# A change to a kernel

A Trainium2 kernel in raw Bass. Each change is traced through the code before it is run; then its result is given, and at the end why.

## The inputs

From the reference program:

~~~python
kernel_name = 'mk_cond_resid_d4_seqx_r4_8e9143'
~~~

The reference program's inputs, by name, type and shape:

~~~text
x: float32 [16, 256, 256]
itok_B_0_7: int32 [16]
condB_zX: float32 [16]
condB_zY: float32 [16]
condB_zR: float32 [16]
fside_BxSxS_0: float32 [16, 256, 256]
itok_B_18_1004: int32 [16]
itok_B_0_2: int32 [16]
L0_cond_weight: float32 [8, 256, 256]
L0_cond_bias: float32 [8, 256]
L2_cond_Wq: float32 [256, 256]
L2_cond_bq: float32 [256]
L2_cond_Wk: float32 [256, 256]
L2_cond_bk: float32 [256]
L2_cond_Wv: float32 [256, 256]
L2_cond_bv: float32 [256]
L2_cond_Wo: float32 [256, 256]
L2_cond_bo: float32 [256]
L2_cond_b_prev: float32 [1, 1, 256]
L2_cond_b_self: float32 [1, 1, 256]
L3_cond_wi: float32 [5, 256, 1024]
L3_cond_wo: float32 [5, 1024, 256]
L3_cond_swi: float32 [2, 256, 1024]
L3_cond_swo: float32 [2, 1024, 256]
L3_cond_g1: float32 [768, 256]
L3_cond_g2: float32 [256, 3]
~~~

## The kernel

This version passes the check below. Parts that the changes do not touch are left out, as marked.

~~~python
from contextlib import ExitStack
import numpy as np
import concourse.bass as bass
from concourse import mybir
ALU = mybir.AluOpType
ACT = mybir.ActivationFunctionType
F32 = mybir.dt.float32
F32R = mybir.dt.float32r
BF16 = mybir.dt.bfloat16
F16 = mybir.dt.float16
I32 = mybir.dt.int32
AX_X = mybir.AxisListType.X
P = 128
B = 16
S = 256
D = 256
C = D // P
H = 16
DH = D // H
SCALE = 1.0 / DH ** 0.5
HALF = H // 2
F = 1024
FC = F // P
NE = 3
CHOSEN = 2
# ... lines 26 to 32 stand in the diff
ROWS_MAX = MASK_ROW + 1
# ... lines 34 to 60 stand in the diff
FAMILIES = {"S": H, "E": H, "m": 2, "x1": 1, "q": 1, "lap": 1, "ks": 1, "vs": 1, "kp": 1, "vp": 1, "self": 1}
ACT_FREES = ("E", "m", "q", "ks", "vs")
def family(name):
    if name in FAMILIES:
        return name, 0
    return (name[0], int(name[1:])) if name[0] in FAMILIES and name[1:].isdigit() else (None, 0)
RING = [x for x in PE_BODY if family(x)[0]]
# ... lines 68 to 76 stand in the diff
FIRST, LAST = 2, B
def in_turn(i, names):
    for name in names:
        if not isinstance(i, int) or 0 <= i - lag(name) < B:
# ... lines 81 to 90 stand in the diff
        return
    eng.wait_ge(sem, value)
def build(nc, x, side, seq_len, subject, label, z, w0, b0, wqkvo, vecs, wi, wo, swi, swo,
          g1, g2, consts, iota, out):
    with ExitStack() as ctx:
        def sb(name, shape, dt=F32):
            return ctx.enter_context(nc.sbuf_tensor(name, shape, dt))
        def bank(name):
            return ctx.enter_context(nc.psum_tensor(name, [P, 512], F32))
        def sem(name):
            return ctx.enter_context(nc.semaphore(name))
        exp_hi = sb("exp_hi", [P, NE, 2 * C * F], F32R)
        exp_lo = sb("exp_lo", [P, NE, 2 * C * F], F32R)
        raw = sb("raw", [P, C * F])
        lin_hi = sb("lin_hi", [P, 4, C * D], F32R)
        lin_lo = sb("lin_lo", [P, 4, C * D], F32R)
        gate1 = sb("gate1", [P, NE * C, D])
        gate2 = sb("gate2", [P, C, 3])
# ... lines 109 to 114 stand in the diff
        len_sb = sb("len_sb", [B, 1], I32)
        len_f = sb("len_f", [B, 1])
        subject_sb = sb("subject_sb", [1, B], I32)
        label_sb = sb("label_sb", [1, B], I32)
        x_raw = sb("x_raw", [P, C, S])
        s_raw = sb("s_raw", [P, C, S])
        w0_raw = sb("w0_raw", [P, C, D])
# ... lines 122 to 125 left out
        x1T = sb("x1T", [P, C, S])
        att = sb("att", [P, C, D])
# ... lines 128 to 136 left out
        react = sb("react", [P, C, S])
        beside = sb("beside", [P, C, S])
        v_rest = beside
# ... lines 140 to 143 left out
        x3T = sb("x3T", [P, C, S])
        x3_hi = sb("x3_hi", [P, C, S], F32R)
        x3_lo = sb("x3_lo", [P, C, S], F32R)
# ... lines 147 to 154 stand in the diff
        p_self = sb("p_self", [P, C, H])
        m_parts = sb("m_parts", [P, C, 2, 3 * HALF], BF16)
        m_rest = sb("m_rest", [P, C, HALF])
        max_rows = sb("max_rows", [3 * HALF, S], BF16)
        mask_rows = max_rows[0:B, :]
        prob = sb("prob", [P, NPROB, 2 * S])
# ... lines 161 to 174 stand in the diff
        pv_bank = [pv[:, t, :] for t in range(C)]
        hid_bank = [bank("hid0"), bank("hid1")]
        out_bank = [bank("out0"), bank("out1")]
        choice_in = sem("choice_in")
        consts_in = sem("consts_in")
        gate_in = sem("gate_in")
# ... lines 181 to 184 left out
        rows_set = sem("rows_set")
        lin_hi_done = sem("lin_hi_done")
        lin_split = sem("lin_split")
        x_in = sem("x_in")
# ... lines 189 to 195 stand in the diff
        q_part_done = sem("q_part_done")
        q_rest_done = sem("q_rest_done")
# ... lines 198 to 203 left out
        in_split = sem("in_split")
# ... lines 205 to 208 left out
        x2_hi = sem("x2_hi")
        q_split = sem("q_split")
# ... lines 211 to 216 stand in the diff
        k_placed = sem("k_placed")
        mask_placed = sem("mask_placed")
# ... lines 219 to 226 left out
        prob_split_dve = sem("prob_split_dve")
        prob_split_pool = sem("prob_split_pool")
        pv_done = sem("pv_done")
# ... lines 230 to 238 left out
        w_split = sem("w_split")
# ... lines 240 to 244 left out
        e_out_done = sem("e_out_done")
# ... lines 246 to 252 left out
        chosen_added = sem("chosen_added")
# ... lines 254 to 263 left out
        def wait_filled(eng, i, name):
            kind, n = family(name)
            wait(eng, filled[kind], FAMILIES[kind], i, n + 1)
        def wait_freed(eng, i, name):
# ... lines 268 to 286 stand in the diff
        def expert_w(part, e):
            w_in = part[:, e, 0:C * F].rearrange("p (k f) -> p k f", k=C)
            w_out = part[:, e, C * F:2 * C * F].rearrange("p (f d) -> p f d", d=D)
# ... lines 290 to 292 left out
        def _(sp):
            def load_x(b):
                sp.dma_start(x_raw[:, :, :], x[bass.ds(b, 1)].rearrange("o (c p) t -> p (o c) t", p=P)).then_inc(x_in, 16)
            def load_s(b):
                sp.dma_start(s_raw[:, :, :], side[bass.ds(b, 1)].rearrange("o (c p) t -> p (o c) t", p=P)).then_inc(s_in, 16)
            def chooser(row, b, count):
                return sp.value_load(row[0:1, bass.ds(b, 1)], min_val=0, max_val=count - 1)
            def load_w0(who):
                sp.dma_start(w0_raw[:, :, :], w0[bass.ds(who, 1)].rearrange("o (k p) f -> p (o k) f", p=P)).then_inc(w0_in, 16)
            def load_small(b, who):
# ... lines 303 to 313 stand in the diff
                    sp.dma_start(raw[:, at], swi[e, half * P:(half + 1) * P]).then_inc(shared_in[half], 16)
                else:
                    chunks = F // 2
                    sp.dma_start(raw[:, at].rearrange("p (f d) -> p f d", d=D),
                                 swo[e, half * chunks:(half + 1) * chunks].rearrange("(f p) d -> p f d", p=P)).then_inc(shared_in[half], 16)
            def place(rows, bands, parts, n, done):
                for band, part in enumerate(bands):
# ... lines 321 to 339 stand in the diff
                    sp.dma_start(k_rows[MASK_ROW:MASK_ROW + 1, :, :],
                                 mask_dram[bass.ds(i, 1), :].unsqueeze(1).to_broadcast([1, H, S])).then_inc(mask_placed, 16)
                    place(q_rows, Q_BANDS, q_parts, 0, q_placed)
                    place(q_rows, Q_BANDS, q_parts, 1, q_placed)
                    place(q_rows, Q_BANDS, q_parts, 2, q_placed)
                    wait(sp, k_part_done, 2 * C, i, 2 * C)
                    place(k_rows, K_BANDS, k_parts, 0, k_placed)
                    place(k_rows, K_BANDS, k_parts, 1, k_placed)
# ... lines 348 to 350 left out
                elif name in ("m0", "m1"):
                    half = int(name[1])
                    wait_freed(sp, i, name)
                    sp.dma_start(q_rows[ROWS_MAX:ROWS_EXP, half * HALF:(half + 1) * HALF, :], max_rows[:, :]).then_inc(max_placed, 16)
                elif name == "wi_load":
# ... lines 356 to 365 stand in the diff
            sp.dma_start(subject_sb[:, :], subject).then_inc(choice_in, 16)
            load_x(0)
# ... lines 368 to 393 left out
            for i in range(FIRST):
                for name, seq in in_turn(i, SP_FIRST):
                    if name in SP_BODY:
                        stage(name, seq)
                    if seq == 0 and name in SHARED_AT[1:-1]:
                        n = SHARED_AT.index(name) + 1
                        sp.wait_ge(w_split, n - 1)
                        load_shared(n)
            with sp.Fori(FIRST, LAST) as i:
                for name, seq in in_turn(i, SP_BODY):
                    stage(name, seq)
# ... lines 405 to 414 stand in the diff
            def product(acc, w_hi, w_lo, a_hi, a_lo, first, last):
                nc.tensor.matmul(acc, w_hi, a_hi, start=first, stop=False)
                nc.tensor.matmul(acc, w_hi, a_lo, start=False, stop=False)
# ... lines 418 to 439 left out
            def open_bank(i, name):
                u, turn = RING.index(name), i + lag(name)
                while True:
# ... lines 443 to 448 left out
                        break
                    if turn < 0:
# ... lines 451 to 474 stand in the diff
                    for h in range(H - BEHIND, H):
                        attend(i, h)
                    return
                psum = open_bank(i, name)
                if name == "x1":
                    wait(pe, in_split, 3, i, 2)
# ... lines 481 to 486 left out
                elif name == "lap":
                    wait(pe, x1_split, 1, i, 1)
                    for c in range(C):
                        acc, beside_c = psum[:, c * S:(c + 1) * S], lap_mats[:, c * P:(c + 1) * P]
# ... lines 491 to 514 left out
                elif name in ("m0", "m1"):
                    half = int(name[1])
# ... lines 517 to 530 left out
            def hidden(s, j):
# ... lines 532 to 542 left out
                for f in range(2):
                    at = (2 * (s % STEPS) + f) * P
# ... lines 545 to 563 left out
            def rest(name, j):
                if name == "aT":
                    wait(pe, att_done, 1, j, 1)
                    wait(pe, half_done, 1, j, 1)
                    transposed(pv_bank[0], att).then_inc(att_turned, 1)
# ... lines 569 to 571 left out
                elif name[0] == "H":
                    hidden(int(name[1:]), j)
# ... lines 574 to 585 stand in the diff
                    for c in range(C):
                        last = nc.tensor.matmul(out_bank[0][:, 0:3], gate_h[:, c, :], gate2[:, c, :],
# ... lines 588 to 591 left out
            def bias_products():
                pe.wait_ge(lin_in, 64)
                pe.wait_ge(consts_in, 16 * 6)
                for c in range(C):
                    for k in range(C):
                        at = k * D + c * P
                        nc.tensor.matmul(pv_bank[0][:, c:c + 1], raw[:, at:at + P], vec[:, k, B_SELF:B_SELF + 1],
                                         start=(k == 0), stop=(k == C - 1))
                for c in range(C):
                    for k in range(C):
                        at = C * D + k * D + c * P
# ... lines 603 to 632 left out
        def _(act):
            def front(name, i):
# ... lines 635 to 647 left out
                elif name == "ks":
# ... lines 649 to 652 left out
                    last.then_inc(freed["ks"], 1)
                elif name == "q":
# ... lines 655 to 657 left out
                    for c in range(C):
                        last = nc.scalar.activation(q_full[:, c, :], psum[:, c, :], ACT.Identity, bias=ebias[:, 0, c:c + 1])
# ... lines 660 to 666 stand in the diff
                    nc.scalar.activation(q_parts[1], q_rest[:, :, :], ACT.Copy).then_inc(q_part_done, 1)
                elif name == "x1_parts":
                    wait_freed(act, i, "x1")
                    nc.scalar.activation(x_hi[:, :, :], x1T[:, :, :], ACT.Copy).then_inc(x1_hi, 1)
                elif name == "x2_parts":
                    wait_freed(act, i, "lap")
                    nc.scalar.activation(x_hi[:, :, :], react[:, :, :], ACT.Copy).then_inc(x2_hi, 1)
# ... lines 674 to 679 left out
                elif name == "kq":
                    wait_freed(act, i, "kp")
                    for c in range(C):
                        nc.scalar.activation(k_parts[1][:, c, :], k_rest[:, c, :], ACT.Copy).then_inc(k_part_done, 1)
                elif name == "vs":
# ... lines 685 to 687 left out
                    nc.scalar.activation(v_self[:, :, :], chunked(front_psum(name)), ACT.Copy).then_inc(freed["vs"], 1)
                elif name == "vp":
# ... lines 690 to 698 stand in the diff
                        last = nc.scalar.activation(x2b[:, c, :], react[:, c, :], ACT.Identity, bias=vec[:, c, BO:BO + 1])
                    last.then_inc(x2b_done, 1)
                elif name in ("m0", "m1"):
                    half = int(name[1])
                    heads = slice(half * HALF, (half + 1) * HALF)
                    wait_filled(act, i, name)
                    wait(act, max_placed, 16 * 2, i, 16 * half)
                    nc.scalar.activation(max_rows[:, :], front_psum(name)[0:3 * HALF, :].bitcast(BF16)[:, 0:S], ACT.Copy).then_inc(freed["m"], 1)
                    wait(act, d_self_done, 2, i, half + 1)
                    nc.scalar.activation(p_self[:, :, heads], d_self[:, :, heads], ACT.Exp, scale=SCALE).then_inc(p_self_done, 1)
# ... lines 709 to 721 stand in the diff
                    last.then_inc(freed["E"], 1)
            def shared_hi_part(n):
                to, at = shared_piece(n)
# ... lines 725 to 731 stand in the diff
                wait(act, step_done, LSTEPS, j, (e + 1) * STEPS)
                if e == 0:
# ... lines 734 to 736 left out
                last.then_inc(e_out_done, 1)
            def rest(name, j):
# ... lines 739 to 754 left out
                elif name == "logits":
                    wait(act, logits_read, 1, j, 1)
                    nc.scalar.activation(gate_s[:, 4:7], gate_s[:, 1:4], ACT.Exp).then_inc(gate_exp, 1)
# ... lines 758 to 763 stand in the diff
                        n = 9 + (e + 1) % NE
                        nc.scalar.activation(e_out[:, e, :, :], e_out[:, e, :, :], ACT.Copy, scale=gate_s[:, n:n + 1]).then_inc(scaled, 1)
# ... lines 766 to 784 left out
        def _(dve):
            link_sems = {"early": early_link, "attention": attention_link, "rest": rest_link}
# ... lines 787 to 791 left out
            def front(name, i):
                def linkf(ins):
                    link(ins, "early" if name in EARLY else "attention", i)
# ... lines 795 to 828 left out
                elif name == "kp":
# ... lines 830 to 833 left out
                    last.then_inc(freed["kp"], 1)
                elif name == "k3":
                    for c in range(C):
                        wait(dve, k_part_done, 2 * C, i, C + c + 1)
                        last = nc.vector.tensor_tensor(k_parts[2][:, c, :], k_rest[:, c, :], k_parts[1][:, c, :], ALU.subtract)
                    last.then_inc(k_split, 1)
                elif name == "vp":
# ... lines 841 to 849 stand in the diff
                    h = int(name[1:])
                    wait_filled(dve, i, name)
                    nc.vector.tensor_reduce(s_max[:, :, h:h + 1], psum, AX_X, ALU.max).then_inc(freed["S"], 1)
                    if h % HALF == HALF - 1:
                        half = h // HALF
                        heads = slice(half * HALF, (half + 1) * HALF)
                        own, top = s_self[:, :, heads], s_max[:, :, heads]
                        first, second, third = (m_parts[:, :, half, n * HALF:(n + 1) * HALF] for n in range(3))
                        wait_freed(dve, i, name)
                        nc.vector.scalar_tensor_tensor(top, top, 1.0, own, ALU.mult, ALU.max).then_inc(max_done, 1)
                        wait(dve, max_done, 2, i, half + 1)
                        linkf(nc.vector.tensor_scalar(first, top, -1.0, None, ALU.mult))
                        nc.vector.scalar_tensor_tensor(m_rest[:, :, :], top, -1.0, first, ALU.mult, ALU.subtract)
                        linkf(nc.vector.scalar_tensor_tensor(second, top, -1.0, first, ALU.mult, ALU.subtract))
                        nc.vector.scalar_tensor_tensor(third, m_rest[:, :, :], 1.0, second, ALU.mult, ALU.subtract).then_inc(max_split, 1)
                        nc.vector.scalar_tensor_tensor(d_self[:, :, heads], own, 1.0, top, ALU.mult, ALU.subtract).then_inc(d_self_done, 1)
# ... lines 866 to 875 stand in the diff
                    heads = slice(0, HALF)
                    for t in range(C):
                        sums = pv[:, t, 0:HALF * VW].rearrange("p (h w) -> p h w", w=VW)
                        nc.vector.tensor_reduce(att[:, t, 0:HALF * DH].rearrange("p (h d) -> p h d", d=DH),
                                                sums[:, :, 0:3 * DH].rearrange("p h (g d) -> p h d g", g=3), AX_X, ALU.add)
                    sums = pv[:, :, 0:HALF * VW].rearrange("p t (h w) -> p t h w", w=VW)
                    nc.vector.tensor_tensor(den[:, :, heads], sums[:, :, :, 3 * DH], p_self[:, :, heads], ALU.add).then_inc(pv_freed, 1)
                    wait(dve, pv_freed, 1, i, 1)
                    nc.vector.reciprocal(den[:, :, heads], den[:, :, heads]).then_inc(den_done, 1)
                elif name == "att":
                    wait(dve, pv_done, H, i, H)
# ... lines 887 to 899 stand in the diff
                    last.then_inc(att_done, 1)
            def rest(name, j):
                def linke(ins):
                    link(ins, "rest", j)
                if name == "aT":
                    wait(dve, att_hi_done, 1, j, 1)
                    psum = chunked(pv_bank[0])
                    for c in range(C):
                        last = nc.vector.scalar_tensor_tensor(ak_lo[:, c, :], psum[:, c, :], vec[:, c, BV:BV + 1],
                                                              ak_hi[:, c, :].bitcast(F32), ALU.add, ALU.subtract)
                    last.then_inc(att_split, 1)
# ... lines 911 to 921 stand in the diff
                    nc.vector.tensor_tensor(x3_lo[:, :, :], x3T[:, :, :], x3_hi[:, :, :].bitcast(F32), ALU.subtract).then_inc(x3_split, 1)
                elif name[0] == "H":
                    s = int(name[1:])
# ... lines 925 to 930 stand in the diff
                        last = nc.vector.tensor_scalar(gate_h[:, c, :], out_bank[c][:, S:S + 1].to_broadcast([P, P]), 0.0, None, ALU.max)
                    last.then_inc(gate_relu, 1)
                elif name == "logits":
# ... lines 934 to 952 left out
            def setup():
                dve.wait_ge(lin_in, 64)
                for n, w in enumerate(LIN_ORDER):
                    cols = slice(w * C * D, (w + 1) * C * D)
# ... lines 957 to 978 left out
        def _(pool):
            def split_shared(n):
                to, at = shared_piece(n)
                pool.wait_ge(shared_hi, n + 1)
                nc.gpsimd.tensor_tensor(exp_lo[:, n // 4, to], raw[:, at], exp_hi[:, n // 4, to].bitcast(F32),
                                        ALU.subtract).then_inc(w_split, 1)
            def split_chosen(n, j):
                wait(pool, chosen_hi, PARTS, j, n + 1)
                hi, lo, source = chosen_piece(n)
                nc.gpsimd.tensor_tensor(lo, source, hi.bitcast(F32), ALU.subtract).then_inc(w_split, 1)
            def stage(name, i):
                first = isinstance(i, int) and i == 0
                if name[0:2] in ("wi", "wo"):
                    split_chosen(int(name[2]) + STEPS * (name[1] == "o"), i)
                elif name in ("x_parts", "w_parts", "s_parts"):
                    n = ("x_parts", "w_parts", "s_parts").index(name)
                    raw_part, hi, lo = ((x_raw, x_hi, x_lo), (w0_raw, p_hi, p_lo), (s_raw, s_hi, s_lo))[n]
# ... lines 996 to 1011 left out
                elif name == "sum":
                    y = e_out[:, CHOSEN, :, :]
                    wait(pool, scaled, NE - 1, i, NE - 1)
                    wait(pool, chosen_added, 1, i, 1)
                    nc.gpsimd.tensor_tensor(y, y, e_out[:, 0, :, :], ALU.add).then_inc(mix_link, 1)
                    wait(pool, mix_link, 1, i, 1)
                    nc.gpsimd.tensor_tensor(y, y, e_out[:, 1, :, :], ALU.add).then_inc(mixed, 1)
                elif name == "vp":
# ... lines 1020 to 1026 stand in the diff
                    own = v_self[:, :, :].rearrange("p t (h d) -> p (t h) d", d=DH)
                    nc.gpsimd.tensor_tensor(own, own, p_self[:, :, :].rearrange("p t h -> p (t h)").unsqueeze(2).to_broadcast([P, C * H, DH]),
                                            ALU.mult).then_inc(own_done, 1)
                elif name == "norm":
                    cols = slice(0, HALF * DH)
                    wait(pool, den_done, 1, i, 1)
                    wait(pool, own_done, 1, i, 1)
                    nc.gpsimd.tensor_tensor(att[:, :, cols], att[:, :, cols], v_self[:, :, cols], ALU.add).then_inc(norm_link, 1)
                    wait(pool, norm_link, 1, i, 1)
                    for t in range(C):
                        by_head = att[:, t, cols].rearrange("p (h d) -> p h d", d=DH)
                        last = nc.gpsimd.tensor_tensor(by_head, by_head, den[:, t, 0:HALF].unsqueeze(2).to_broadcast([P, HALF, DH]),
                                                       ALU.mult)
                    last.then_inc(half_done, 1)
# ... lines 1041 to 1056 stand in the diff
                    stage(name, seq)
            with pool.Fori(FIRST, LAST) as i:
# ... lines 1059 to 1063 left out
def kernel(**inputs):
# ... lines 1065 to 1076 left out
    lap = np.zeros((C, P, P), np.float32)
# ... lines 1078 to 1082 left out
    ones = np.zeros((P, C, H), np.float32)
# ... lines 1084 to 1105 left out
~~~

## The check

Each version is built for the chip and then run in the instruction-level simulator with its race detector on. The run must end, and the outputs must be finite and agree with the reference within bounds. A version can fail by a data race, a semaphore race, a deadlock, NaN or inf, wrong values, a read of memory that it has not written, or a refusal by the build. The simulator fills memory that was never written with NaN and refuses most reads of bytes that still belong to an earlier tile.

## Change 1, to the kernel above

~~~diff
--- before.py
+++ after.py
@@ -26,7 +26,6 @@
 STEPS = 4
 LSTEPS = NE * STEPS
 VW = 3 * DH + 1
-VF = DH + 1
 Q_BANDS = [0, 0, 0, 1, 1, 2]
 K_BANDS = [0, 1, 2, 0, 1, 0]
 MASK_ROW = len(Q_BANDS) * DH
@@ -34,27 +33,29 @@
 ROWS_EXP = ROWS_MAX + 3
 MASKED = -1.0e30
 PE_BODY = """
-H0 S0 S1 H1 S2 S3 P0 S4 S5 H2 S6 S7 P1 H3 m0 S8 S9 P2 H4 S10 S11 P3
-E0 H5 E1 S12 P4 E2 S13 H6 E3 S14 P5 E4 S15 H7 E5 P6 E6 m1 H8 E7
+H0 S0 S1 H1 S2 S3 P0 S4 S5 H2 S6 S7 P1 H3 S8 S9 P2 m0 H4 S10 S11 P3 H5
+E0 S12 E1 P4 E2 S13 H6 E3 S14 P5 E4 S15 H7 E5 P6 E6 H8 m1 E7
 x1 P7 q E8 H9 E9 lap P8 E10 E11 H10 E12 kp P9 E13 H11 E14 P10 E15 P11 pvend
-ks gate aT vs logits wo vp self logits_free
+ks aT vs gate wo logits vp self logits_free
 """.split()
 ACT_BODY = """
-H0 wi0 H1 wi1 H2 wi2 wi3 x_parts H3 m0 H4 w_parts P3 E0 H5 E1 E2 H6 wo0 E3 E4 wo1 H7 E5 s_parts E6 m1 H8 wo2 E7
-x1_parts wo3 react P7 q E8 H9 E9 qa x2_parts E10 E11 qb H10 E12 kp E13 kq H11 E14 E15 P11 ks aT vs logits x3_parts vp sum
+H0 wi0 x3_keep H1 wi1 H2 wi2 wi3 H3 wo0 m0 H4 wo1 x_parts P3 H5 w_parts E0 E1 wo2 E2 H6 E3 wo3 E4 H7 E5 s_parts E6 H8 m1 E7
+x1_parts react q E8 P7 H9 E9 qa E10 x2_parts E11 qb H10 E12 kp E13 kq H11 E14 E15 P11
+ks aT vs x3_parts logits vp sum
 """.split()
 DVE_BODY = """
-S0 S1 H0 S2 S3 H1 S4 S5 S6 H2 S7 H3 S8 S9 x_parts S10 H4 S11 S12 E1 H5 S13 H6 S14 E3 S15 H7 E5 H8 E7
-x1 x1_parts react H9 lap half x2_parts H10 kp k3 H11 att relu aT logits mix scale wo x3_parts vp self
+S0 S1 H0 S2 S3 H1 S4 S5 S6 S7 H2 S8 H3 S9 x_parts S10 H4 gate0 S11 S12 H5 E1 S13 H6 S14 E3 S15 H7 E5 H8 E7
+x1 x1_parts react H9 half lap gate1 x2_parts H10 E11 kp E13 k3 H11 E15
+att gate2 aT relu wo x3_parts vp logits self mix scale
 """.split()
 POOL_BODY = """
-wi0 wi1 wi2 wi3 x_parts w_parts E0 E2 wo0 E4 wo1 s_parts E6 m1 wo2 wo3 x1 qa norm qb ks sum vp
+wi0 wi1 wi2 wi3 wo0 x_parts wo1 w_parts E0 wo2 E2 wo3 E4 s_parts E6 m1 x1 E8 qa E9 norm E10 qb E12 E14 ks vp sum
 """.split()
 SP_BODY = """
-m0 wo_load m1 x1 lap wi_load qb E15 kp k3 sum
+load wo0 wo1 wo2 wo3 m0 m1 wi_load E15 kp k3 sum
 """.split()
 S_OF, E_OF = [f"S{h}" for h in range(H)], [f"E{h}" for h in range(H)]
-PRESENT = "x_parts w_parts s_parts x1 x1_parts react q qa qb lap x2_parts ks vs kp kq k3 vp self".split()
+PRESENT = "load x_parts w_parts s_parts x1 x1_parts react q qa qb lap x2_parts ks vs kp kq k3 vp self".split()
 PREVIOUS = S_OF + E_OF + "m0 m1 half norm pvend att aT wo x3_parts wi_load".split()
 def lag(name):
     return 0 if name in PRESENT else 1 if name in PREVIOUS else 2
@@ -68,9 +69,8 @@
 assert len(RING) % 2 == 0 and len(RING) == sum(FAMILIES.values())
 EARLY = ("x_parts", "x1", "react", "lap")
 SHARED_AT = ["ks", "vp", "E0", "E2", "E4", "E6", "m1", "E8"]
-SHARED_POOL = SHARED_AT[:-1] + ["norm"]
 SHARED = len(SHARED_AT)
-SP_FIRST = "m0 wo_load E0 E2 E4 E6 m1 x1 lap wi_load qb E15 kp k3 vp sum".split()
+SP_FIRST = "load wo0 wo1 wo2 wo3 m0 E0 E2 E4 E6 m1 wi_load E15 kp k3 vp sum".split()
 assert [x for x in SP_FIRST if x in SP_BODY] == SP_BODY
 LIN_ORDER = [0, 1, 2, 3]
 PARTS = 2 * STEPS
@@ -81,10 +81,12 @@
             yield name, i - lag(name)
 NPROB = 3
 BEHIND = 2
-N_LO_DVE = [sum(g % 2 for g in range(h + 1)) for h in range(HALF)]
-N_LO_POOL = [h + 1 - N_LO_DVE[h] for h in range(HALF)]
+HI_DVE = (11, 13, 15)
+LO_DVE = (1, 3, 5, 7) + HI_DVE
+N_LO_DVE = [sum(g in LO_DVE for g in range(h + 1)) for h in range(H)]
+N_LO_POOL = [h + 1 - N_LO_DVE[h] for h in range(H)]
 BQ, BK, BO, BV, B_PREV, B_SELF, NVEC = range(7)
-LINKS = {"early": 4, "attention": 8, "rest": 3}
+LINKS = {"early": 4, "attention": 4 + 5 + len(HI_DVE), "rest": 8}
 def wait(eng, sem, per_turn, turn, n):
     value = turn * per_turn + n
     if isinstance(value, int) and value <= 0:
@@ -109,6 +111,7 @@
         ident = sb("ident", [P, P])
         ident_half = sb("ident_half", [P, P], BF16)
         head_ones = sb("head_ones", [P, C * H])
+        ones = sb("ones", [P, 1])
         lap_mats = sb("lap_mats", [P, C * P], F32R)
         vec = sb("vec", [P, C, NVEC])
         ebias = sb("ebias", [P, 3, C])
@@ -147,8 +150,7 @@
         q_rows = sb("q_rows", [P, H, S], BF16)
         k_rows = sb("k_rows", [P, H, S], BF16)
         v_self = sb("v_self", [P, C, D])
-        v_cols = sb("v_cols", [P, C, HALF, VW], BF16)
-        v_full = sb("v_full", [P, C, HALF, VF])
+        v_cols = sb("v_cols", [P, C, H, VW], BF16)
         s_self = sb("s_self", [P, C, H])
         s_max = sb("s_max", [P, C, H])
         d_self = sb("d_self", [P, C, H])
@@ -161,14 +163,18 @@
         prob_hi = sb("prob_hi", [P, NPROB, 2 * S], F16)
         prob_lo = sb("prob_lo", [P, NPROB, 2 * S], F16)
         den = sb("den", [P, C, H])
-        q_parts = [prob_hi[:, n, :].bitcast(BF16).rearrange("p (c t) -> p c t", c=C) for n in range(3)]
-        k_parts = [prob_lo[:, n, :].bitcast(BF16).rearrange("p (c t) -> p c t", c=C) for n in range(3)]
+        w0_halves, x1_halves, x_halves = ([t[:, c, :].bitcast(BF16).rearrange("p (c t) -> p c t", c=C) for c in range(C)]
+                                          for t in (w0_raw, x1T, x_raw))
+        q_parts = [w0_halves[0], w0_halves[1], x1_halves[0]]
+        k_parts = [x1_halves[1], x_halves[0], x_halves[1]]
         hid_hi = sb("hid_hi", [P, 2, 2 * S], F32R)
         hid_lo = sb("hid_lo", [P, 2, 2 * S], F32R)
         e_out = sb("e_out", [P, NE, C, S])
         gate_h = sb("gate_h", [P, C, P])
+        gate_terms = sb("gate_terms", [P, D])
+        x3_kept = sb("x3_kept", [P, C, S])
         gate_s = sb("gate_s", [P, 12])
-        iota_sb = gate_h[0:B, :, :].rearrange("b c p -> b (c p)")
+        iota_sb = gate_terms[0:B, :]
         mask_dram = nc.dram_tensor("mask_scratch", (B, S), BF16, kind="Internal").ap()
         front_bank = [bank("front0"), bank("front1")]
         pv = ctx.enter_context(nc.psum_tensor("pv", [P, C, 512], F32))
@@ -189,7 +195,7 @@
         s_in = sem("s_in")
         w0_in = sem("w0_in")
         small_in = sem("small_in")
-        raw_in = sem("raw_in")
+        raw_in = [sem(f"raw{n}_in") for n in range(STEPS)]
         shared_in = [sem("shared_even_in"), sem("shared_odd_in")]
         filled = {kind: sem(f"{kind}_filled") for kind in FAMILIES}
         freed = {kind: sem(f"{kind}_freed") for kind in FAMILIES}
@@ -211,6 +217,8 @@
         qk_done = sem("qk_done")
         x2_split = sem("x2_split")
         x3_done = sem("x3_done")
+        x3_copied = sem("x3_copied")
+        gate_terms_done = sem("gate_terms_done")
         x3_hi_done = sem("x3_hi_done")
         x3_split = sem("x3_split")
         q_placed = sem("q_placed")
@@ -268,19 +276,18 @@
             kind, n = family(name)
             wait(eng, freed[kind], FAMILIES[kind], i, n + 1)
         def wait_prob_split(eng, i, h):
-            if h % 2:
+            if h in LO_DVE:
                 wait(eng, prob_split_dve, N_LO_DVE[-1], i, N_LO_DVE[h])
             else:
                 wait(eng, prob_split_pool, N_LO_POOL[-1], i, N_LO_POOL[h])
         def chosen_piece(n):
-            size = C * F // STEPS
+            size, source = C * F // STEPS, raw[:, n % STEPS * C * F // STEPS:(n % STEPS + 1) * C * F // STEPS]
             if n < STEPS:
-                cols = [part.rearrange("p (k f) -> p k f", k=C)[:, :, n * F // STEPS:(n + 1) * F // STEPS]
-                        for part in (exp_hi[:, CHOSEN, 0:C * F], exp_lo[:, CHOSEN, 0:C * F], raw[:, :])]
-            else:
-                at = slice((n - STEPS) * size, (n - STEPS + 1) * size)
-                cols = [exp_hi[:, CHOSEN, C * F:2 * C * F][:, at], exp_lo[:, CHOSEN, C * F:2 * C * F][:, at], raw[:, at]]
-            return cols
+                at = slice(n * F // STEPS, (n + 1) * F // STEPS)
+                hi, lo = (part[:, CHOSEN, 0:C * F].rearrange("p (k f) -> p k f", k=C)[:, :, at] for part in (exp_hi, exp_lo))
+                return hi, lo, source.rearrange("p (k f) -> p k f", k=C)
+            at = slice(C * F + (n - STEPS) * size, C * F + (n - STEPS + 1) * size)
+            return exp_hi[:, CHOSEN, at], exp_lo[:, CHOSEN, at], source
         def shared_piece(n):
             size = C * F // 2
             return slice(n % 4 * size, (n % 4 + 1) * size), slice(n % 2 * size, (n % 2 + 1) * size)
@@ -303,11 +310,14 @@
                 sp.dma_start(b0_sb[:, :], b0[bass.ds(who, 1)].rearrange("o p c -> (o p) c")).then_inc(small_in, 16)
                 sp.dma_start(z_sb[:, :], z[bass.ds(b, 1)].to_broadcast([P, 3])).then_inc(small_in, 16)
             def load_wi(kind):
-                sp.dma_start(raw[:, :].rearrange("p (k f) -> p k f", k=C),
-                             wi[bass.ds(kind, 1)].rearrange("o (k p) f -> p (o k) f", p=P)).then_inc(raw_in, 16)
-            def load_wo(kind):
-                sp.dma_start(raw[:, :].rearrange("p (f d) -> p f d", d=D),
-                             wo[bass.ds(kind, 1)].rearrange("o (f p) d -> p (o f) d", p=P)).then_inc(raw_in, 16)
+                for n in range(STEPS):
+                    sp.dma_start(raw[:, n * C * F // STEPS:(n + 1) * C * F // STEPS].rearrange("p (k f) -> p k f", k=C),
+                                 wi[bass.ds(kind, 1), :, n * F // STEPS:(n + 1) * F // STEPS].rearrange("o (k p) f -> p (o k) f", p=P)
+                                 ).then_inc(raw_in[n], 16)
+            def load_wo(kind, n):
+                sp.dma_start(raw[:, n * C * F // STEPS:(n + 1) * C * F // STEPS].rearrange("p (f d) -> p f d", d=D),
+                             wo[bass.ds(kind, 1), n * F // STEPS:(n + 1) * F // STEPS, :].rearrange("o (f p) d -> p (o f) d", p=P)
+                             ).then_inc(raw_in[n], 16)
             def load_shared(n):
                 e, half, (_, at) = n // 4, n % 2, shared_piece(n)
                 if n % 4 < 2:
@@ -321,19 +331,16 @@
                     if part == n:
                         sp.dma_start(rows[band * DH:(band + 1) * DH, :, :], parts[n]).then_inc(done, 16)
             def stage(name, i):
-                if name == "x1":
-                    who = chooser(subject_sb, (i + 1) % B, w0.shape[0])
-                    wait_freed(sp, i, "x1")
-                    load_x((i + 1) % B)
-                    wait(sp, in_split, 3, i, 2)
+                if name == "load":
+                    if isinstance(i, int) and i == 0:
+                        return
+                    who = chooser(subject_sb, i, w0.shape[0])
+                    wait(sp, q_placed, 16 * 6, i - 1, 16 * 6)
+                    wait(sp, k_placed, 16 * 6, i - 1, 16 * 6)
+                    load_x(i)
                     load_w0(who)
-                elif name == "lap":
-                    who = chooser(subject_sb, (i + 1) % B, w0.shape[0])
-                    wait_freed(sp, i, "lap")
-                    load_small((i + 1) % B, who)
-                elif name == "qb":
-                    wait(sp, q_split, 1, i, 1)
-                    load_s((i + 1) % B)
+                    load_s(i)
+                    load_small(i, who)
                 elif name == "E15":
                     wait_filled(sp, i, name)
                 elif name == "kp":
@@ -356,10 +363,11 @@
                     kind = chooser(label_sb, i, wi.shape[0])
                     wait(sp, w_split, PARTS, i, SHARED)
                     load_wi(kind)
-                elif name == "wo_load":
+                elif name[0:2] == "wo":
+                    n = int(name[2])
                     kind = chooser(label_sb, i, wo.shape[0])
-                    wait(sp, w_split, PARTS, i, SHARED + STEPS)
-                    load_wo(kind)
+                    wait(sp, w_split, PARTS, i, SHARED + n + 1)
+                    load_wo(kind, n)
                 elif name == "sum":
                     wait(sp, mixed, 1, i, 1)
                     sp.dma_start(out[bass.ds(i, 1)].rearrange("o (c p) t -> p (o c) t", p=P), e_out[:, CHOSEN, :, :]).then_inc(stored, 16)
@@ -405,10 +413,10 @@
             for i in range(LAST, B + 2):
                 for name, seq in in_turn(i, SP_BODY):
                     stage(name, seq)
-            sp.wait_ge(x_in, 16 * (B + 1))
-            sp.wait_ge(s_in, 16 * (B + 1))
-            sp.wait_ge(w0_in, 16 * (B + 1))
-            sp.wait_ge(small_in, 32 * (B + 1))
+            sp.wait_ge(x_in, 16 * B)
+            sp.wait_ge(s_in, 16 * B)
+            sp.wait_ge(w0_in, 16 * B)
+            sp.wait_ge(small_in, 32 * B)
             sp.wait_ge(stored, 16 * (B + 1))
         @block.tensor
         def _(pe):
@@ -451,24 +459,18 @@
                         break
                 return front_psum(name)
             def attend(i, h):
-                if h < HALF:
-                    wait_prob_split(pe, i, h)
-                else:
-                    wait_freed(pe, i, f"E{h}")
+                wait_prob_split(pe, i, h)
                 if h == 0:
                     wait(pe, v_split, 1, i, 1)
                 if h == HALF:
                     wait(pe, pv_freed, 1, i, 1)
                 for t in range(C):
+                    acc = pv[:, t, (h % HALF) * VW:(h % HALF + 1) * VW]
                     for k in range(C):
-                        at, start, stop = k * S + t * P, k == 0, k == C - 1
-                        if h < HALF:
-                            acc = pv[:, t, h * VW:(h + 1) * VW]
-                            nc.tensor.matmul(acc, prob_hi[:, h % NPROB, at:at + P], v_cols[:, k, h, :], start=start, stop=False)
-                            last = nc.tensor.matmul(acc, prob_lo[:, h % NPROB, at:at + P], v_cols[:, k, h, :], start=False, stop=stop)
-                        else:
-                            acc = pv[:, t, (h - HALF) * VF:(h - HALF + 1) * VF]
-                            last = nc.tensor.matmul(acc, prob[:, h % NPROB, at:at + P], v_full[:, k, h - HALF, :], start=start, stop=stop)
+                        at = k * S + t * P
+                        nc.tensor.matmul(acc, prob_hi[:, h % NPROB, at:at + P], v_cols[:, k, h, :], start=(k == 0), stop=False)
+                        last = nc.tensor.matmul(acc, prob_lo[:, h % NPROB, at:at + P], v_cols[:, k, h, :],
+                                                start=False, stop=(k == C - 1))
                 last.then_inc(pv_done, 1)
             def front(name, i):
                 if name == "pvend":
@@ -574,12 +576,9 @@
                 elif name[0] == "P":
                     project(int(name[1:]), j)
                 elif name == "gate":
-                    wait(pe, e_out_done, NE, j, NE)
-                    for c in range(C):
-                        for e in range(NE):
-                            for k in range(C):
-                                last = nc.tensor.matmul(out_bank[c][:, S:S + 1], gate1[:, (e + 1) % NE * C + k, c * P:(c + 1) * P],
-                                                        e_out[:, e, k, 0:1], start=((e, k) == (0, 0)), stop=((e, k) == (NE - 1, C - 1)))
+                    wait(pe, gate_terms_done, 1, j, 1)
+                    for c in range(C):
+                        last = nc.tensor.matmul(out_bank[c][:, S:S + 1], gate_terms[:, c * P:(c + 1) * P], ones[:, :], start=True, stop=True)
                     last.then_inc(gate_done, 1)
                 elif name == "logits":
                     wait(pe, gate_relu, 1, j, 1)
@@ -660,7 +659,6 @@
                     last.then_inc(freed["q"], 1)
                 elif name == "qa":
                     wait_freed(act, i, "q")
-                    wait(act, pv_done, H, i - 1, HALF)
                     nc.scalar.activation(q_parts[0], q_full[:, :, :], ACT.Copy).then_inc(q_part_done, 1)
                 elif name == "qb":
                     wait(act, q_rest_done, 1, i, 1)
@@ -690,9 +688,7 @@
                     wait_filled(act, i, name)
                     psum = chunked(front_psum(name))
                     for t in range(C):
-                        v = psum[:, t, :].rearrange("p (h d) -> p h d", d=DH)
-                        nc.scalar.activation(v_full[:, t, :, 0:DH], v[:, HALF:H, :], ACT.Copy)
-                        last = nc.scalar.activation(v_cols[:, t, :, 0:DH], v[:, 0:HALF, :], ACT.Copy)
+                        last = nc.scalar.activation(v_cols[:, t, :, 0:DH], psum[:, t, :].rearrange("p (h d) -> p h d", d=DH), ACT.Copy)
                     last.then_inc(v_hi, 1)
                     wait(act, x3_done, 1, i - 1, 1)
                     for c in range(C):
@@ -709,13 +705,11 @@
                 elif name[0] == "E":
                     h = int(name[1:])
                     wait_filled(act, i, name)
-                    if NPROB <= h < NPROB + HALF:
+                    if h >= NPROB:
                         wait_prob_split(act, i, h - NPROB)
-                    elif h >= NPROB + HALF:
-                        wait(act, pv_done, H, i, h - NPROB + 1)
                     psum = front_psum(name)
                     last = nc.scalar.activation(prob[:, h % NPROB, :], psum[:, :], ACT.Exp, scale=SCALE)
-                    if h < HALF:
+                    if h not in HI_DVE:
                         if h >= NPROB:
                             wait(act, pv_done, H, i, h - NPROB + 1)
                         last = nc.scalar.activation(prob_hi[:, h % NPROB, :], psum[:, :], ACT.Exp, scale=SCALE)
@@ -725,7 +719,7 @@
                 act.wait_ge(shared_in[n % 2], 16 * (n // 2 + 1))
                 nc.scalar.activation(exp_hi[:, n // 4, to], raw[:, at], ACT.Copy).then_inc(shared_hi, 1)
             def chosen_hi_part(n, j):
-                wait(act, raw_in, 32, j, 16 * (1 + n // STEPS))
+                wait(act, raw_in[n % STEPS], 32, j, 16 * (1 + n // STEPS))
                 hi, _, source = chosen_piece(n)
                 nc.scalar.activation(hi, source, ACT.Copy).then_inc(chosen_hi, 1)
             def keep_output(e, j):
@@ -758,6 +752,10 @@
                 elif name == "x3_parts":
                     wait(act, x3_done, 1, j, 1)
                     nc.scalar.activation(x3_hi[:, :, :], x3T[:, :, :], ACT.Copy).then_inc(x3_hi_done, 1)
+                elif name == "x3_keep":
+                    wait(act, x3_done, 1, j, 1)
+                    wait(act, chosen_added, 1, j - 1, 1)
+                    nc.scalar.activation(x3_kept[:, :, :], x3T[:, :, :], ACT.Copy).then_inc(x3_copied, 1)
                 elif name == "sum":
                     wait(act, gate_set, 1, j, 1)
                     for e in (0, 1):
@@ -841,9 +839,9 @@
                     wait(dve, v_hi, 1, i, 1)
                     wait(dve, k_split, 1, i, 1)
                     for t in range(C):
-                        v = psum[:, t, 0:HALF * DH].rearrange("p (h d) -> p h d", d=DH)
+                        v = psum[:, t, :].rearrange("p (h d) -> p h d", d=DH)
                         first, second = (v_cols[:, t, :, n * DH:(n + 1) * DH] for n in range(2))
-                        nc.vector.tensor_tensor(v_rest[:, t, 0:HALF * DH].rearrange("p (h d) -> p h d", d=DH), v, first, ALU.subtract)
+                        nc.vector.tensor_tensor(v_rest[:, t, :].rearrange("p (h d) -> p h d", d=DH), v, first, ALU.subtract)
                         last = nc.vector.tensor_tensor(second, v, first, ALU.subtract)
                     last.then_inc(freed["vp"], 1)
                 elif name[0] == "S":
@@ -866,10 +864,11 @@
                 elif name[0] == "E":
                     h = int(name[1:])
                     wait_freed(dve, i, name)
-                    if h >= NPROB:
+                    if h in HI_DVE:
                         wait(dve, pv_done, H, i, h - NPROB + 1)
-                    nc.vector.scalar_tensor_tensor(prob_lo[:, h % NPROB, :], prob[:, h % NPROB, :], 1.0, prob_hi[:, h % NPROB, :],
-                                                   ALU.mult, ALU.subtract).then_inc(prob_split_dve, 1)
+                        linkf(nc.vector.tensor_copy(prob_hi[:, h % NPROB, :], prob[:, h % NPROB, :]))
+                    nc.vector.tensor_tensor(prob_lo[:, h % NPROB, :], prob[:, h % NPROB, :], prob_hi[:, h % NPROB, :],
+                                            ALU.subtract).then_inc(prob_split_dve, 1)
                 elif name == "half":
                     wait(dve, pv_done, H, i, HALF)
                     wait(dve, p_self_done, 2, i, 1)
@@ -887,13 +886,15 @@
                     wait(dve, p_self_done, 2, i, 2)
                     wait(dve, own_done, 1, i, 1)
                     heads = slice(HALF, H)
-                    sums = pv[:, :, 0:HALF * VF].rearrange("p t (h w) -> p t h w", w=VF)
-                    linkf(nc.vector.tensor_tensor(den[:, :, heads], sums[:, :, :, DH], p_self[:, :, heads], ALU.add))
-                    linkf(nc.vector.reciprocal(den[:, :, heads], den[:, :, heads]))
+                    sums = pv[:, :, 0:HALF * VW].rearrange("p t (h w) -> p t h w", w=VW)
+                    linkf(nc.vector.tensor_tensor(den[:, :, heads], sums[:, :, :, 3 * DH], p_self[:, :, heads], ALU.add))
+                    nc.vector.reciprocal(den[:, :, heads], den[:, :, heads])
                     for t in range(C):
-                        own = v_self[:, t, HALF * DH:D].rearrange("p (h d) -> p h d", d=DH)
                         by_head = att[:, t, HALF * DH:D].rearrange("p (h d) -> p h d", d=DH)
-                        linkf(nc.vector.tensor_tensor(by_head, sums[:, t, :, 0:DH], own, ALU.add))
+                        linkf(nc.vector.tensor_reduce(by_head, sums[:, t, :, 0:3 * DH].rearrange("p h (g d) -> p h d g", g=3), AX_X, ALU.add))
+                    for t in range(C):
+                        own = v_self[:, t, HALF * DH:D]
+                        linkf(nc.vector.tensor_tensor(att[:, t, HALF * DH:D], att[:, t, HALF * DH:D], own, ALU.add))
                     for t in range(C):
                         by_head = att[:, t, HALF * DH:D].rearrange("p (h d) -> p h d", d=DH)
                         last = nc.vector.tensor_tensor(by_head, by_head, den[:, t, heads].unsqueeze(2).to_broadcast([P, HALF, DH]), ALU.mult)
@@ -911,11 +912,12 @@
                 elif name == "scale":
                     wait(dve, gate_set, 1, j, 1)
                     y = e_out[:, CHOSEN, :, :]
-                    nc.vector.scalar_tensor_tensor(y, y, gate_s[:, 9:10], x3T[:, :, :], ALU.mult, ALU.add).then_inc(chosen_added, 1)
+                    wait(dve, x3_copied, 1, j, 1)
+                    nc.vector.scalar_tensor_tensor(y, y, gate_s[:, 9:10], x3_kept[:, :, :], ALU.mult, ALU.add).then_inc(chosen_added, 1)
                 elif name == "wo":
                     wait(dve, wo_done, 1, j, 1)
                     wait(dve, x2b_done, 1, j, 1)
-                    wait(dve, chosen_added, 1, j, 0)
+                    wait(dve, x3_copied, 1, j, 0)
                     nc.vector.tensor_tensor(x3T[:, :, :], chunked(pv_bank[1]), x2b[:, :, :], ALU.add).then_inc(x3_done, 1)
                 elif name == "x3_parts":
                     wait(dve, x3_hi_done, 1, j, 1)
@@ -925,6 +927,20 @@
                     wait(dve, hid_hi_done, LSTEPS, j, s + 1)
                     nc.vector.scalar_tensor_tensor(hid_lo[:, s % 2, :], hid_bank[s % 2][:, :], 0.0,
                                                    hid_hi[:, s % 2, :].bitcast(F32), ALU.max, ALU.subtract).then_inc(hid_split, 1)
+                elif name[:-1] == "gate":
+                    e = int(name[-1])
+                    wait(dve, e_out_done, NE, j, e + 1)
+                    if e == 0:
+                        dve.wait_ge(gate_in, 32)
+                    for k in range(C):
+                        w, y = gate1[:, (e + 1) % NE * C + k, :], e_out[:, e, k, 0:1]
+                        if (e, k) == (0, 0):
+                            linke(nc.vector.tensor_scalar(gate_terms[:, :], w, y, None, ALU.mult))
+                        elif (e, k) == (NE - 1, C - 1):
+                            nc.vector.scalar_tensor_tensor(gate_terms[:, :], w, y, gate_terms[:, :], ALU.mult, ALU.add
+                                                           ).then_inc(gate_terms_done, 1)
+                        else:
+                            linke(nc.vector.scalar_tensor_tensor(gate_terms[:, :], w, y, gate_terms[:, :], ALU.mult, ALU.add))
                 elif name == "relu":
                     wait(dve, gate_done, 1, j, 1)
                     for c in range(C):
@@ -1020,7 +1036,7 @@
                     wait_freed(pool, i, "vp")
                     for t in range(C):
                         second, third = (v_cols[:, t, :, n * DH:(n + 1) * DH] for n in (1, 2))
-                        last = nc.gpsimd.tensor_tensor(third, v_rest[:, t, 0:HALF * DH].rearrange("p (h d) -> p h d", d=DH), second, ALU.subtract)
+                        last = nc.gpsimd.tensor_tensor(third, v_rest[:, t, :].rearrange("p (h d) -> p h d", d=DH), second, ALU.subtract)
                     last.then_inc(v_split, 1)
                 elif name == "m1":
                     wait(pool, p_self_done, 2, i, 2)
@@ -1041,16 +1057,14 @@
                 elif name[0] == "E":
                     h = int(name[1:])
                     wait_freed(pool, i, name)
-                    if h >= NPROB:
-                        wait(pool, pv_done, H, i, h - NPROB + 1)
                     nc.gpsimd.tensor_tensor(prob_lo[:, h % NPROB, :], prob[:, h % NPROB, :], prob_hi[:, h % NPROB, :],
                                             ALU.subtract).then_inc(prob_split_pool, 1)
-                if first and name in SHARED_POOL:
-                    split_shared(SHARED_POOL.index(name))
+                if first and name in SHARED_AT:
+                    split_shared(SHARED_AT.index(name))
             nc.gpsimd.memset(q_rows[:, :, :], 1.0).then_inc(rows_set, 1)
             nc.gpsimd.memset(k_rows[:, :, :], 1.0).then_inc(rows_set, 1)
             nc.gpsimd.memset(v_cols[:, :, :, :], 1.0).then_inc(rows_set, 1)
-            nc.gpsimd.memset(v_full[:, :, :, :], 1.0).then_inc(rows_set, 1)
+            nc.gpsimd.memset(ones[:, :], 1.0).then_inc(rows_set, 1)
             pool.wait_ge(rows_set, 4)
             for i in range(FIRST):
                 for name, seq in in_turn(i, POOL_BODY):
~~~

### Trace

1. The diff in order.
 - Constants: VF dropped. All five order lists are rewritten: `x3_keep`, `gate0/1/2`, SP `load` and `wo0..3` are new, and pool and DVE gain E8..E15 splits. PRESENT gains `load`. SHARED_POOL and SP_FIRST change.
 - HI_DVE, LO_DVE and N_LO_* now span 16 heads. LINKS becomes attention 12, rest 8.
 - Buffers: `ones`, `gate_terms` and `x3_kept` are new, `v_cols` covers H heads, `v_full` is gone. q_parts/k_parts alias w0_raw, x1T, x_raw, and iota_sb aliases gate_terms.
 - Semaphores: raw_in becomes four; x3_copied and gate_terms_done are new.
 - SP: weight loads are cut in four, and x/w0/s/small loads merge into `load`. Tail waits use B.
 - PE: `attend` has one form, and `gate` is a product with `ones`.
 - ACT: qa, vp, E, chosen_hi_part and x3_keep change. DVE: vp, E, att, scale, wo and gate terms. Pool: vp, E, shared split and memset.

2. Counts. LO_DVE is 1,3,5,7,11,13,15, seven heads, and DVE_BODY lists those seven E names. Pool lists E0 E2 E4 E6 E8 E9 E10 E12 E14, nine, equal to N_LO_POOL[-1] = 16-7. Attention links: two per half in S7 and S15 make 4; `att` has den, two reduces, two adds, 5; three copies; 12. The five new rest links are gate0 two, gate1 two, gate2 one; with the old 3 that is 8. These agree.

3. Does the prob ring lose an order? Pool E4 and E6 dropped their pv_done wait, but `wait_freed(pool, i, name)` follows ACT's second Exp, which sits after `wait(act, pv_done, H, i, h - NPROB + 1)`. DVE E5 and E7 close the same way. For 11, 13 and 15 ACT skips prob_hi, and DVE waits pv_done itself before the copy. prob slot 0 is used by h=15, then by the next sequence's h=0. PE waited for split 15 in `attend` before it filled that E0, and `wait_filled` carries this to ACT.

4. Unlinked reciprocal in `att`: four linked instructions stand between it and the multiply that reads den. The VectorE queue is strict FIFO, and the later link increments come after it. This is the form that m_rest also uses. Closed.

5. Aliases. q_parts[0] overwrites w0_raw[:,0], read by w_parts. PE x1 waits `in_split, 3, i, 2`, and q follows x1 on PE. ACT qb runs after its own x2_parts, which waited for freed lap. The writer of q_parts[2] in x1T is left out. Refilling is guarded: `load` waits q_placed and k_placed to 96 for turn i-1, that is 96 at i=1 and 1440 at i=15. Loads total 1+15 = B, assuming the left-out setup loads one of each, which matches the tail waits.

6. Weight pieces. wo n waits w_split 8j+8+n+1, so piece n of wi has been read by both engines. raw_in[n] gets 16 for wi and 16 for wo, matching `wait(act, raw_in[n % STEPS], 32, j, ...)`. The eight shared pieces on pool fall at ks, vp, E0, E2, E4, E6, m1 and E8, all present in POOL_BODY.

7. Attention columns: HALF*VW = 8*49 = 392, within 512 fp32 of a bank. v_cols for all 16 heads get first from ACT, second from DVE, third from pool, and 1.0 from the memset. The next ACT vp waits for PE's vp product, which stands after pvend.

8. Gate. gate_terms[p, m] sums w*y over e and k. The product with ones sums partitions into out_bank[c][:, 256]. gate2 waits e_out_done 3j+3, so ACT has read out_bank. Ones is written before pool's `rows_set` 4 wait, hence before every w_split increment. iota_sb is [16,256] and is needed before gate0 at trip 2; its setup reader is left out.

9. x3_keep for j=i-2 waits x3_done j+1 (DVE wo in trip i-1) and chosen_added j (trip i-1). DVE wo for i-1 waits x3_copied i-1, met by x3_keep early in trip i. No cycle there.

10. Does gate0 stall the score chain? DVE order is S10 H4 gate0 S11. It needs ACT P3, hence PE `H4 S10 S11 P3`. PE S11 reuses m0's bank, freed by ACT m0 before P3. PE needs no DVE S11 before P3. Closed.

11. The end of the body was reordered on PE, ACT, DVE and pool. ACT: `ks aT vs x3_parts logits vp sum`. DVE: `att gate2 aT relu wo x3_parts vp logits self mix scale`. PE: `ks aT vs gate wo logits vp self logits_free`. Does the ACT pair logits/vp fit the opposite DVE pair vp/logits?
 - Lags: vp is in PRESENT, 0; logits is in neither list, 2. Both are live first in trip i=2: vp for 2, logits for 0.
 - DVE vp begins with `wait(dve, v_hi, 1, i, 1)`, so v_hi ≥ 3. The third increment is ACT vp(2), `last.then_inc(v_hi, 1)`.
 - ACT vp(2) stands after ACT logits(0), whose first line is `wait(act, logits_read, 1, j, 1)`, logits_read ≥ 1. It then reads gate_s[:, 1:4] for Exp.
 - The increment of logits_read is in left-out lines. PE writes only PSUM, pool cannot read PSUM, and ACT's logits stage starts by waiting. The stage that takes logits from out_bank[0][:, 0:3] into gate_s is therefore DVE `logits`, which now stands after DVE vp.

12. By hand, trip 2. DVE passes x3_parts(1) and stops in vp(2) at v_hi=2, wanting 3. ACT passes x3_parts(1) and stops in logits(0) at logits_read=0, wanting 1. ACT vp(2) is never issued, nor DVE logits(0). PE can issue logits(0) and the vp product, but neither raises v_hi or logits_read.

13. Could the old order have held this cycle too? Old DVE ran `att relu aT logits mix scale wo x3_parts vp self` and old ACT `logits x3_parts vp sum`: logits came before vp on both. The inversion is new. In trips 0 and 1 logits has a negative sequence and is skipped, so vp passes there.

14. SBUF growth per partition: v_cols +1568, v_full -1088, gate_terms +1024, x3_kept +2048, ones +4, about 3.5 KiB. The total cannot be formed because allocations are left out.

15. Weighing: the data orders examined hold where printed, with a small unseen space risk. The cycle ACT logits → DVE logits → DVE vp → ACT vp → ACT logits is met on every schedule at trip 2, since each queue keeps its order. The one unseen link is the increment of logits_read, and the printed dataflow leaves DVE `logits` as its source. The forecast is a run that stops with ACT and DVE waiting on each other.

Verdict before the run: it deadlocks (chance of passing: 4 in 100).

### Result

The version failed with a data race.

~~~text
RaceCondition: Single-core race (core 0)
READ(w0_raw) without proper synchronization with prior op WRITE(w0_raw) which is Activation instruction #8, but this READ is only synchronized with Activation instructions through #4. The current op is SDMA packets on HWDGE queue of SP (qSPDynamicHW) engines 0,1,2,3,4,5,6,7,8,9,10,11,12,13,14,15 (#23 on engine 0).
Prior Instruction I-2875 : ACT Activation wait:S[q_freed]>=1 out=[dt.bfloat16@w0_raw_set:[[1024, 128], [1, 512]]] in=[dt.float32@q_full_set:[[512, 128], [1, 512]], 0, 1, 0] func=ActivationFunctionType.Copy  update:S[q_part_done]++1
Current Instruction I-109 :  SP DMACopy out=[dt.bfloat16@q_rows_set:[[4096, 16], [512, 8], [1, 512]]] in=[dt.bfloat16@w0_raw_set:[[1024, 128], [1, 1], [1, 512]]] queue=qSPDynamicHW mode=Copy oob_is_err=True cce_op=AluOpType.bypass single_packet=False ant_dge_precooked=False  update:S[q_placed]+=16
~~~

## Trying a fix

The message pairs Activation instruction #8, I-2875, the `qa` copy into `w0_raw` as `q_parts[0]` that raises `q_part_done`, with SP copy I-109, which reads it into `q_rows` and raises `q_placed`. SP is synchronised only through Activation #4. The change deleted SP stage `qb`, and with `load_s` went `wait(sp, q_split, 1, i, 1)`, the only printed wait for the q parts. In the first sequence `kp` now places them unguarded; its `k_part_done` wait comes later. A repair must wait for all three parts: `q_split` likely follows `qb` on pool, after both ACT copies. Directly before the first q `place` is enough, and also orders `load` through `q_placed`. Separately, steps 11 and 12 found the DVE/ACT inversion that this race preceded; `logits` returns before `vp` on DVE.

~~~diff
--- before.py
+++ after.py
@@ -47,5 +47,5 @@
 S0 S1 H0 S2 S3 H1 S4 S5 S6 S7 H2 S8 H3 S9 x_parts S10 H4 gate0 S11 S12 H5 E1 S13 H6 S14 E3 S15 H7 E5 H8 E7
 x1 x1_parts react H9 half lap gate1 x2_parts H10 E11 kp E13 k3 H11 E15
-att gate2 aT relu wo x3_parts vp logits self mix scale
+att gate2 aT relu wo x3_parts logits vp self mix scale
 """.split()
 POOL_BODY = """
@@ -347,4 +347,5 @@
                     sp.dma_start(k_rows[MASK_ROW:MASK_ROW + 1, :, :],
                                  mask_dram[bass.ds(i, 1), :].unsqueeze(1).to_broadcast([1, H, S])).then_inc(mask_placed, 16)
+                    wait(sp, q_split, 1, i, 1)
                     place(q_rows, Q_BANDS, q_parts, 0, q_placed)
                     place(q_rows, Q_BANDS, q_parts, 1, q_placed)
~~~

The restored wait puts every q placement behind the split, and `q_split` needs no SP work later than this point. With `logits` before `vp` on both DVE and ACT, the trip 2 cycle opens; PE already issues `logits` first. Neither edit alters a count or a byte of space. The remaining risk is an alias or reordered stage resting on left-out lines that the first race hid. Chance of passing: 66 in 100.

The patched version passed the check.

The pass confirms that the wait orders SP's q copies after the ACT write in the message. It does not test the `logits` hunk alone, so the deadlock behind it remains a reading that rests on left-out lines, as does the place where `q_split` is raised. The merged loads, the aliases and the four-piece weights stay. The patched version was not run on a chip.

## Why change 1 failed

The Trainium skill's overview pages give the deciding rule: engines run their own streams and meet only through semaphores, so a copy issued from SP needs a wait that covers the write it reads. Before the change the old SP_BODY ran `qb E15 kp`, and the wait in `qb` covered everything that SP issued later, the placements included.

The `logits` hunk rests on another rule: each queue keeps its order, so two engines that wait on each other's stages must take those stages in an order that both can follow.

A chip could place stale w0 bytes as q (not run).

The trace in hindsight. Step 5 examined the aliases only for earlier readers and for refilling ("Refilling is guarded"). It never asked what orders `place(q_rows, Q_BANDS, q_parts, 0, q_placed)` after `qa`. Step 1 recorded that loads merge into `load`, but not that the deleted `qb` stage carried `wait(sp, q_split, 1, i, 1)`. The removed `-` lines beside the unchanged `kp` stage showed it.

Steps 11 and 12 named a second fault: ACT `logits` before `vp` against DVE `vp` before `logits`, met at trip 2. The race comes at the first sequence, so the verdict named the wrong failure even if that cycle is real. The cycle itself was not run: the race stopped the first run, and the patched version puts `logits` before `vp` on both engines. The printed lines make it likely, with the increment of `logits_read` left out.

Step 4 reaches a true result, but "The VectorE queue is strict FIFO" would not carry it alone: the Trainium skill's VectorE page says the drain does not make a same-engine read-after-write safe, and that one intervening VectorE instruction removes the fault it measured. The four linked instructions in between close it, as the one between the write and the read of m_rest does there.

To carry over. When a change deletes or merges a stage on any engine's queue, list each wait in the deleted stage and find every later instruction on that queue, DMA or compute, that relied on it, not only the one beside it.
